# A change to a kernel

A Trainium2 kernel in raw Bass. Each change is traced through the code before it is run; then its result is given, and at the end why.

## The inputs

From the reference program:

~~~python
kernel_name = 'mk_vit_tower_d1_tok_img512_r4_a38f97'
~~~

The reference program's inputs, by name, type and shape:

~~~text
x: float32 [128, 64, 64, 3]
L0_tok_conv_w: float32 [16, 16, 15, 128]
L0_tok_conv_b: float32 [128]
L0_tok_gamma: float32 [128]
L0_tok_beta: float32 [128]
L0_tok_dense_w: float32 [128, 128]
L0_tok_dense_b: float32 [128]
L0_attn_wq: float32 [128, 128]
L0_attn_bq: float32 [128]
L0_attn_wk: float32 [128, 128]
L0_attn_bk: float32 [128]
L0_attn_wv: float32 [128, 128]
L0_attn_bv: float32 [128]
L0_attn_wg: float32 [128, 128]
L0_attn_bg: float32 [128]
L0_ffn_gate_w: float32 [64, 128]
L0_ffn_w1: float32 [64, 128, 64]
L0_ffn_w3: float32 [64, 128, 64]
L0_ffn_w2: float32 [64, 64, 128]
L0_ffn_sw1: float32 [128, 128]
L0_ffn_sw3: float32 [128, 128]
L0_ffn_sw2: float32 [128, 128]
~~~

## The kernel

This version passes the check below. Parts that the changes do not touch are left out, as marked.

~~~python
from contextlib import ExitStack
import numpy as np
import concourse.bass as bass
from concourse import mybir
F32 = mybir.dt.float32
BF16 = mybir.dt.bfloat16
I32 = mybir.dt.int32
U32 = mybir.dt.uint32
ALU = mybir.AluOpType
ACT = mybir.ActivationFunctionType
AX = mybir.AxisListType
P = 128
IMAGES, SIDE, CH = 128, 64, 3
PATCH = 16
GRID = SIDE // PATCH
T = GRID * GRID
TOKENS = IMAGES * T
NT = TOKENS // P
TG = 4
NG = NT // TG
GN = TG * P
TS = 2
NS = NT // TS
GB = IMAGES // NG
KP = PATCH * PATCH * CH
NCH = KP // P
NL = 3
HC = NCH // NL
EDGE = PATCH * CH
# ... lines 30 to 35 stand in the diff
HID = 64
BLK = 128
EG = 4
NEG = NE // EG
# ... lines 40 to 49 stand in the diff
    center = ident - np.float32(1.0 / P)
    gam = (1.0 - 2.0 ** (-5.0 - np.arange(HEADS, dtype=np.float32))).astype(np.float32)
    j, i = np.arange(P)[:, None], np.arange(P)[None, :]
    keep = (j // T == i // T) & (j >= i)
    decay = np.zeros((P, HEADS, P), np.float32)
# ... lines 55 to 57 left out
    before = (j < i).astype(np.float32)
    expert = np.broadcast_to(np.arange(NE, dtype=np.float32), (P, NE))
    left = np.broadcast_to(NE - np.arange(NE, dtype=np.float32), (P, NE))
# ... lines 61 to 63 left out
NC_CONST = 3 * P + 2 * NE + QM + HEADS * P
def tower(nc, xp, xe, wp, we, sq, w13, w2, vecs, rows, cst, out):
    ctx = ExitStack()
    with ctx:
        def sb(name, shape, dt=F32):
            return ctx.enter_context(nc.sbuf_tensor(name, shape, dt))
        def sem(name):
            return ctx.enter_context(nc.semaphore(name))
        buf = nc.dram_tensor("expert_rows", (ROWS, P), F32, kind="Internal").ap()
        C = sb("C", [P, NC_CONST])
        ident = C[:, 0:P]
        center = C[:, P:2 * P]
        before_f = C[:, 2 * P:3 * P]
        expert = C[:, 3 * P:3 * P + NE]
        left = C[:, 3 * P + NE:3 * P + 2 * NE]
        head = C[:, 3 * P + 2 * NE:3 * P + 2 * NE + QM]
        decay = C[:, 3 * P + 2 * NE + QM:NC_CONST]
        V = sb("V", [P, 5])
        conv_b, gamma, beta, bq, bk = (V[:, n:n + 1] for n in range(5))
        R = sb("R", [P, 3 * P])
        vg_bias, dense_bias = R[:, 0:2 * P], R[:, 2 * P:3 * P]
        SQ = sb("SQ", [P, 8 * P + NE])
        dw, wq, wk, wvg, s1, s3, s2, gw = (SQ[:, a:b] for a, b in (
# ... lines 87 to 90 left out
        WP = late_half[:, 0:NCH * 5 * P].rearrange("p (l s c d) -> p l s c d", l=NL, s=5, c=HC)
        W = sb("W", [P, NCH, P])
        WE = sb("WE", [2 * EDGE, 2, P])
        gdw = sb("gdw", [P, P])
        WD = sb("WD", [P, P])
        betab = sb("betab", [P, P])
        cvec = sb("cvec", [P, P])
# ... lines 98 to 104 stand in the diff
        X = sb("X", [P, 2, NCH, GN])
# ... lines 106 to 138 stand in the diff
        xb = sb("xb", [P, NW + 1, EG, P])
        w13o = sb("w13o", [P, EG, P])
        w2o = sb("w2o", [P, EG, P])
        xbT = sb("xbT", [P, 2, EG, BLK])
        gs = sb("gs", [P, 2, EG * BLK])
# ... lines 144 to 147 left out
        ovv = sb("ovv", [P, NE])
        ovw = sb("ovw", [P, NE])
# ... lines 150 to 152 left out
        ovexp = sb("ovexp", [P, NOV], I32)
        ovm = sb("ovm", [P, NOV])
        ova = sb("ova", [P, NOV])
        ovc = sb("ovc", [P, 8])
        ovs = sb("ovs", [P, 1])
# ... lines 158 to 164 stand in the diff
        Y = bank[4:6]
        SH1, SH3 = CONV[:, 0:TS * P], CONV[:, TS * P:2 * TS * P]
        c_in, decay_in, v_in, r_in, sq_in, we_in = (sem(n) for n in (
# ... lines 168 to 188 stand in the diff
        dve_step, pool_step = sem("dve_step"), sem("pool_step")
        count_ps, list_ready = sem("count_ps"), sem("list_ready")
        xb_in = [sem(f"xb_in{n}") for n in range(NW + 1)]
        w13_in, w2_in = [sem(f"w13_in{n}") for n in range(NWL)], [sem(f"w2_in{n}") for n in range(NWL)]
        ow_in = sem("ow_in")
        xbT_ps, xbT_ready, gu_ps, gs_ready, hT_ready, ey_ps, ys_ready = (sem(n) for n in (
            "xbT_ps", "xbT_ready", "gu_ps", "gs_ready", "hT_ready", "ey_ps", "ys_ready"))
        put, put_over, put_late = [sem(f"put{n}") for n in range(NY)], sem("put_over"), sem("put_late")
        sh_ps, shg_ready, shT_ready, so_ps, so_ready = (sem(n) for n in (
            "sh_ps", "shg_ready", "shT_ready", "so_ps", "so_ready"))
        pr_in = [sem(f"pr_in{n}") for n in range(NS)]
# ... lines 200 to 207 left out
        def run_before(g):
            return g + 1 if g < OVER else g + 2
# ... lines 210 to 216 stand in the diff
        def first_blocks(g):
            return buf[g * EG * CAP:(g + 1) * EG * CAP].rearrange("(e s) w -> s e w", e=EG)[0:BLK]
        @block.sync
        def _(sp):
            def load_group(g):
                if g >= 2:
                    sp.wait_ge(conv_ps, g - 1)
# ... lines 224 to 228 left out
                sp.dma_start(XE[:, g % 2], xe[g]).then_inc(x_in[g % 2][NL], 16)
            load_group(0)
            sp.dma_start(WE[:, :, :], we.rearrange("(c k) d -> k c d", k=2 * EDGE)).then_inc(we_in, 16)
            sp.dma_start(V[:, :], vecs).then_inc(v_in, 16)
            sp.dma_start(SQ[:, :], sq).then_inc(sq_in, 16)
            sp.dma_start(C[:, 0:NC_CONST - HEADS * P], cst[:, 0:NC_CONST - HEADS * P]).then_inc(c_in, 16)
            sp.dma_start(R[:, :], rows.partition_broadcast(P)).then_inc(r_in, 16)
# ... lines 236 to 243 stand in the diff
                sp.dma_start(main[:, n * FILLR:(n + 1) * FILLR], fill[:, :, :]).then_inc(filled, 16)
            load_group(3)
            for n in range(SPARES):
                sp.dma_start(spare[:, n * FILLR:(n + 1) * FILLR], fill[:, :, :]).then_inc(spare_filled, 16)
            def load_weights():
                for n in range(NWL):
                    c = slice(n * WEX, (n + 1) * WEX)
                    sp.dma_start(EW[:, 0, c], w13[c].rearrange("e d n -> d e n")).then_inc(w13_in[n], 16)
                sp.wait_ge(w_ready, NL)
# ... lines 253 to 304 left out
        def _(pe):
            def conv(g, j):
# ... lines 307 to 318 left out
                mm = nc.tensor.matmul(CONV[:, :], w, x, start=(j == 0), stop=(j == NCH + 1))
                if j == NCH + 1:
                    mm.then_inc(conv_ps, 1)
            def embed(t):
                pe.wait_ge(yT_ready, t // TG + 1)
                if t >= 1:
                    pe.wait_ge(h_ready, t)
# ... lines 326 to 391 stand in the diff
                    pe.wait_ge(so_ready, p)
                x = x2T[:, p * TS:(p + 1) * TS].rearrange("p t n -> p (t n)")
                nc.tensor.matmul(SH1, s1, x, start=True, stop=True)
                nc.tensor.matmul(SH3, s3, x, start=True, stop=True).then_inc(sh_ps, 1)
            def shared_down(p):
                pe.wait_ge(shT_ready, p + 1)
                for n in range(TS):
                    mm = nc.tensor.matmul(SH1[:, n * P:(n + 1) * P], shT[:, n], s2, start=True, stop=True)
# ... lines 400 to 406 left out
            nc.tensor.matmul(VG[:, 0:P], betab[:, :], dw, start=True, stop=True).then_inc(wd_ps, 1)
            pe.wait_ge(wd_ready, 1)
            pe.wait_ge(cvec_ready, 1)
            def conv_step(i, n):
                g, j = (i + 1) // TG + 1, 2 * ((i + 1) % TG) + n
                if i == 0:
                    conv(g, n)
                if g < NG:
# ... lines 415 to 441 stand in the diff
                if not first:
                    pe.wait_ge(xbT_ready, q - back + 1)
                for e in range(EG):
                    mm = nc.tensor.transpose(XT[u][:, e * BLK:(e + 1) * BLK], xb[:, v, e], ident)
                mm.then_inc(xbT_ps, 1)
            def gate_up(q, u, w, first=False, back=2):
# ... lines 448 to 450 left out
                for e in range(EG):
                    mm = nc.tensor.matmul(GU[u][:, e * BLK:(e + 1) * BLK], w[:, e], xbT[:, u, e],
                                          start=True, stop=True)
                mm.then_inc(gu_ps, 1)
            def down(q, u, w, first=False, back=2):
# ... lines 456 to 458 left out
                for e in range(EG):
                    mm = nc.tensor.matmul(Y[u][:, e * P:(e + 1) * P], hT[HID:P, u, e], w[HID:P, e],
# ... lines 461 to 496 left out
        def _(act):
            def evac_y(g):
                act.wait_ge(conv_ps, g + 1)
                if g == 0:
                    act.wait_ge(v_in, 16)
                if g >= 2:
                    act.wait_ge(y_ps, TG * (g - 1))
# ... lines 504 to 539 stand in the diff
                    act.wait_ge(shT_ready, p)
                nc.scalar.activation(shg[:, :], SH1, ACT.Silu).then_inc(shg_ready, 1)
            evac_y(0)
# ... lines 543 to 559 stand in the diff
                    act.wait_ge(gu_ps, q - back + 1)
                nc.scalar.activation(xbT[:, u].rearrange("p e s -> p (e s)"), XT[u][:, :], ACT.Copy
                                     ).then_inc(xbT_ready, 1)
            def gate(q, u, v=0, first=False, back=2):
# ... lines 564 to 566 left out
                nc.scalar.activation(gs[HID:P, u], GU[u][0:HID, :], ACT.Silu).then_inc(gs_ready, 1)
# ... lines 568 to 580 left out
        def _(dve):
            steps = [0]
            def own(ins):
                steps[0] += 1
                ins.then_inc(dve_step, 1)
                dve.wait_ge(dve_step, steps[0])
            for n in range(NL):
# ... lines 588 to 590 left out
                for s in range(2, 5):
                    ins = nc.vector.tensor_tensor(W[:, c], W[:, c], WP[:, n, s], ALU.add)
# ... lines 593 to 600 left out
            dve.wait_ge(c_in, 16)
            nc.vector.tensor_copy(before[:, :], before_f).then_inc(before_ready, 1)
            nc.vector.tensor_scalar(bqm[:, :], head, bq, None, ALU.mult).then_inc(bqm_ready, 1)
            dve.wait_ge(r_in, 16)
            dve.wait_ge(wd_ps, 1)
            nc.vector.tensor_tensor(cvec[:, :], VG[:, 0:P], dense_bias, ALU.add).then_inc(cvec_ready, 1)
            def step(ins):
# ... lines 608 to 720 stand in the diff
                    dve.wait_ge(so_ps, p)
                nc.vector.tensor_tensor(shT[:, :].rearrange("p t n -> p (t n)"), SH3, shg[:, :],
                                        ALU.mult).then_inc(shT_ready, 1)
            def shared_add(p):
                dve.wait_ge(so_ps, p + 1)
# ... lines 726 to 743 stand in the diff
                own(nc.vector.max(ovl[:, 8 * n:8 * n + 8], src[:, :]))
                if n < NOV // 8 - 1:
                    own(nc.vector.match_replace(dst[:, :], ovl[:, 8 * n:8 * n + 8], src[:, :], 0.0))
            own(nc.vector.tensor_scalar(ovf[:, :], ovl[:, :], -1.0, float(NE), ALU.mult, ALU.add))
            nc.vector.tensor_scalar(ovm[:, :], ovl[:, :], 0.5, None, ALU.is_gt)
            own(nc.vector.tensor_scalar(ova[:, :], expert[:, 0:NOV], -1.0, -float(BLK), ALU.add, ALU.mult))
            own(nc.vector.tensor_tensor(ovm[:, :], ovm[:, :], ova[:, :], ALU.mult))
            own(nc.vector.scalar_tensor_tensor(out=ovm[:, :], in0=expert[:, 0:NOV], scalar=float(BLK),
                                               in1=ovm[:, :], op0=ALU.mult, op1=ALU.add))
            nc.vector.scalar_tensor_tensor(out=ovrow[:, :], in0=ovf[:, :], scalar=float(CAP),
                                           in1=ovm[:, :], op0=ALU.mult, op1=ALU.add)
            nc.vector.tensor_scalar(ovexp[:, :], ovf[:, :], float(NE - 1), None, ALU.min)
# ... lines 756 to 761 stand in the diff
                    dve.wait_ge(ey_ps, q - back + 1)
                nc.vector.tensor_tensor(hT[HID:P, u].rearrange("p e s -> p (e s)"), GU[u][HID:P, :],
                                        gs[HID:P, u], ALU.mult).then_inc(hT_ready, 1)
# ... lines 765 to 787 left out
            for p in range(NS):
                dve.wait_ge(pr_in[p], 16 * TOPK * TS)
                dve.wait_ge(so_ready, p + 1)
                for k in range(TOPK):
                    for t in range(p * TS, (p + 1) * TS):
                        ins = nc.vector.scalar_tensor_tensor(out=h[:, t], in0=pr[:, t, k], scalar=pw[:, t, k:k + 1],
# ... lines 794 to 796 left out
                    if k < TOPK - 1:
                        dve.wait_ge(dve_step, last)
                ins.then_inc(fin_ready, 1)
        @block.gpsimd
        def _(pool):
            steps = [0]
            def own(ins):
# ... lines 804 to 819 stand in the diff
                    pool.wait_ge(pos_ps, t - 1)
# ... lines 821 to 853 stand in the diff
            more = pool.value_load(ovn[0:1, 0:1], min_val=0, max_val=NOV // EG - 1)
            for n in range(MORE):
                with pool.If(more > n):
                    pool.wait_ge(put_over, 16 * EG * (n + 2))
            pool.wait_ge(put_over, 16 * EG)
# ... lines 859 to 871 stand in the diff
    import concourse.bacc as bacc
    from concourse.bass_utils import run_bass_kernel_spmd
    x = np.asarray(x)
    img = x.reshape(NG, GB, GRID, PATCH, GRID, PATCH, CH).transpose(0, 3, 5, 6, 2, 4, 1)
# ... lines 876 to 897 left out
    rows = np.concatenate([np.asarray(L0_attn_bv), np.asarray(L0_attn_bg), np.asarray(L0_tok_dense_b)])
# ... lines 899 to 910 left out
~~~

## The check

Each version is built for the chip and then run in the instruction-level simulator with its race detector on. The run must end, and the outputs must be finite and agree with the reference within bounds. A version can fail by a data race, a semaphore race, a deadlock, NaN or inf, wrong values, a read of memory that it has not written, or a refusal by the build. The simulator fills memory that was never written with NaN and refuses most reads of bytes that still belong to an earlier tile. The race detector takes semaphore waits and drains, with what follows from them, as order. Queue order serves between TensorE's matmuls and transposes, except in the row-tile case below; on another engine it does not order a compute instruction's write after an earlier compute instruction's read, whatever the distance. It also counts as data races, when nothing orders them, two engines on one PSUM bank and 32-partition quadrant, reads included; two matmuls from different row tiles of one tiling mode into one bank and quadrant; and two Pool instructions in which different Q7 cores both read or both write the same 16 partitions, the cores being counted from each operand's start partition. A wait on an engine's compute instruction covers its earlier compute instructions. Most reads of SBUF or PSUM bytes last written under another tensor's name are refused, padding included.

## Change 1, to the kernel above

~~~diff
--- before.py
+++ after.py
@@ -30,6 +30,9 @@
 HEADS = 8
 HD = P // HEADS
 QM = 4
+BP = 32
+TB = 64
+NTB = P // TB
 NE = 64
 TOPK = 2
 CAP = 256
@@ -40,10 +43,12 @@
 NOV = 32
 NWL = 4
 WEX = NE // NWL
-BIG = 1 << 20
 LN_TOK, LN = 1e-3, 1e-5
 ROUTE_SCALE = 2.5
-ROWS = NE * CAP + NOV * BLK
+SLOTS = NE * CAP + NOV * BLK
+DROP = SLOTS
+ROWS = SLOTS + P
+assert NE * CAP + TOKENS * TOPK <= DROP and CAP % P == 0
 assert (TOKENS * TOPK) // (BLK + 1) < NOV
 def constants():
     ident = np.eye(P, dtype=np.float32)
@@ -98,7 +103,10 @@
         bqm = sb("bqm", [P, QM])
         before = sb("before", [P, P], BF16)
         ones = sb("ones", [P, P], BF16)
-        mhalf = sb("mhalf", [P, 1])
+        mhalf = sb("mhalf", [P, 3])
+        bvg = sb("bvg", [P, 2 * P], BF16)
+        bpart = sb("bpart", [P, 3, 2 * P], BF16)
+        brest = sb("brest", [P, 2, 2 * P])
         FILLR = 16
         fill = late_half[:, NCH * 5 * P:NCH * 5 * P + FILLR * P].rearrange("p (r d) -> p r d", r=FILLR)
         XR = 8
@@ -106,33 +114,31 @@
         XE = sb("XE", [2 * EDGE, 2, 2, GN])
         yT = sb("yT", [P, 2, GN])
         h = sb("h", [P, NT, P])
-        x2T = sb("x2T", [P, NT, P])
-        st1, st2, st3 = (sb(f"st{n}", [P, 2, 6]) for n in (1, 2, 3))
-        mv1, mv2, mv3 = (sb(f"mv{n}", [P, 2, 2]) for n in (1, 2, 3))
-        ve1, ve2, ve3 = (sb(f"ve{n}", [P, 2, 1]) for n in (1, 2, 3))
-        rs1, rs2, rs3 = (sb(f"rs{n}", [P, 2, 1]) for n in (1, 2, 3))
+        xT = sb("xT", [P, NT + 2, P])
+        x2T, xnT = xT[:, 0:NT], xT[:, NT:NT + 2]
+        EPS, VE = sb("EPS", [P, 3]), sb("VE", [P, 3])
+        stats = sb("stats", [P, 3, 6])
+        MV = sb("MV", [P, 2, 3, 2])
+        RS = sb("RS", [P, 2, 3])
         xn = sb("xn", [P, 2, P])
-        xnT = sb("xnT", [P, 2, P])
         qm = sb("qm", [P, 2, QM, P])
-        kT = sb("kT", [P, 2, 2, P])
+        kT = sb("kT", [P, 2, P])
         vg = sb("vg", [P, 4, 2 * P])
         ST = sb("ST", [P, 2, HEADS, P])
         go = sb("go", [P, P])
         xrow = sb("xrow", [P, XR, P])
         pw = sb("pw", [P, NT, TOPK])
         th = sb("th", [P, 2, NE])
-        sg = sb("sg", [P, NE])
-        top = sb("top", [P, 8])
-        topi = sb("topi", [P, 8], U32)
-        idx = sb("idx", [P, 4, TOPK])
+        top = sb("top", [P, NT, 8])
+        topi = sb("topi", [P, NT, 8], U32)
         OH = sb("OH", [P, 4, TOPK, NE], BF16)
         acc = sb("acc", [P, 3, NE], BF16)
-        ssum = sb("ssum", [P, 1])
-        srec = sb("srec", [P, 1])
+        ssum = sb("ssum", [P, NT, 1])
+        srec = sb("srec", [P, NT, 1])
         mpos = sb("mpos", [P, TOPK, NE])
         pos = sb("pos", [P, TOPK])
-        over = sb("over", [P, TOPK])
-        place = sb("place", [P, TOPK])
+        over = sb("over", [P, NT, TOPK])
+        limit = sb("limit", [P, TOPK])
         slots = sb("slots", [P, TOPK, NT], U32)
         NW = 6
         NY = 4
@@ -158,7 +164,9 @@
         ovn = sb("ovn", [P, 1], I32)
         pr = X[:, :, :, :].rearrange("p a c n -> p (a c n)")[:, 0:NT * TOPK * P].rearrange(
             "p (t k d) -> p t k d", t=NT, k=TOPK)
-        bank = [ctx.enter_context(nc.psum_tensor(f"bank{n}", [P, 512], F32)) for n in range(8)]
+        bank = [ctx.enter_context(nc.psum_tensor(f"bank{n}", [P, 512], F32)) for n in range(5)]
+        S = ctx.enter_context(nc.psum_tensor("scores", [P, 2, 512], F32))
+        bank += [S[:, 0], S[:, 1], ctx.enter_context(nc.psum_tensor("bank7", [P, 512], F32))]
         CONV, A, TR, QK, VG, S0, S1, O = bank
         XT = A, S1
         GU = bank[2:4]
@@ -168,21 +176,21 @@
             "c_in", "decay_in", "v_in", "r_in", "sq_in", "we_in"))
         wp_in = [sem(f"wp_in{n}") for n in range(NL)]
         x_in = [[sem(f"x_in{n}_{part}") for part in range(NL + 1)] for n in range(2)]
-        filled_tile, filled, pr_zeroed = sem("filled_tile"), sem("filled"), sem("pr_zeroed")
-        spare_filled = sem("spare_filled")
-        ones_set, kT_zeroed = sem("ones_set"), sem("kT_zeroed")
+        filled_tile, filled = sem("filled_tile"), sem("filled")
+        spare_filled, drop_filled = sem("spare_filled"), sem("drop_filled")
+        ones_set, ST_zeroed = sem("ones_set"), sem("ST_zeroed")
         w_ready, wd_in_ready, wd_ps, wd_ready, cvec_ready, bqm_ready, before_ready = (sem(n) for n in (
             "w_ready", "wd_in_ready", "wd_ps", "wd_ready", "cvec_ready", "bqm_ready", "before_ready"))
         conv_ps, yT_ready = sem("conv_ps"), sem("yT_ready")
-        y_ps, ystat, r1_ready, h_ready, hstat, r2_ready = (sem(n) for n in (
-            "y_ps", "ystat", "r1_ready", "h_ready", "hstat", "r2_ready"))
-        xn_ready, xnT_ps, xnT_ready = sem("xn_ready"), sem("xnT_ps"), sem("xnT_ready")
+        y_ps, ystat, h_ready, hstat, rs_ready, bvg_ready = (sem(n) for n in (
+            "y_ps", "ystat", "h_ready", "hstat", "rs_ready", "bvg_ready"))
+        xn_ready, turned, xT_ready = sem("xn_ready"), sem("turned"), sem("xT_ready")
         qk_ps, vg_ps, qk_ready, vg_ready, g_ready = (sem(n) for n in (
             "qk_ps", "vg_ps", "qk_ready", "vg_ready", "g_ready"))
-        s_ps, st_ready, av_ps, av_read, h2stat, r3_ready, h2_ready = (sem(n) for n in (
-            "s_ps", "st_ready", "av_ps", "av_read", "h2stat", "r3_ready", "h2_ready"))
-        xf_ready, x2T_ps, x2T_ready, lg_ps, th_ready, oh_ready = (sem(n) for n in (
-            "xf_ready", "x2T_ps", "x2T_ready", "lg_ps", "th_ready", "oh_ready"))
+        s_ps, st_ready, av_ps, av_read, h2stat, h2_ready = (sem(n) for n in (
+            "s_ps", "st_ready", "av_ps", "av_read", "h2stat", "h2_ready"))
+        xf_ready, lg_ps, th_ready, oh_ready = (sem(n) for n in (
+            "xf_ready", "lg_ps", "th_ready", "oh_ready"))
         acc_ready, pos_ps, pos_read, slot_ready = (sem(n) for n in (
             "acc_ready", "pos_ps", "pos_read", "slot_ready"))
         sent = [sem(f"sent{n}") for n in range(XR)]
@@ -210,7 +218,10 @@
         def stores(i):
             return len(range(i % NY, min(i, OVER), NY))
         MORE = NOV // EG - 1
-        LAST = NT + 5
+        LAST = NT + 4
+        FIRST2, LAST2 = 1, NT + 2
+        def turns(i):
+            return min(max(i - FIRST2 + 1, 0), LAST2 - FIRST2 + 1)
         FILLS = NE * CAP // P // FILLR
         SPARES = NOV * BLK // P // FILLR
         assert FILLS * FILLR * P == NE * CAP and SPARES * FILLR * P == NOV * BLK
@@ -236,8 +247,9 @@
             load_group(1)
             sp.dma_start(decay, cst[:, NC_CONST - HEADS * P:]).then_inc(decay_in, 16)
             sp.wait_ge(filled_tile, 1)
+            sp.dma_start(buf[SLOTS:ROWS], fill[:, 0]).then_inc(drop_filled, 16)
             main = buf[0:NE * CAP].rearrange("(p r) w -> p r w", p=P)
-            spare = buf[NE * CAP:].rearrange("(p r) w -> p r w", p=P)
+            spare = buf[NE * CAP:SLOTS].rearrange("(p r) w -> p r w", p=P)
             for n in range(FILLS):
                 if n == 3:
                     load_group(2)
@@ -326,66 +338,68 @@
                 y = yT[:, t // TG % 2, t % TG * P:(t % TG + 1) * P]
                 nc.tensor.transpose(A[:, 0:P], y, ident)
                 nc.tensor.matmul(A[:, P:2 * P], y, WD[:, :], start=True, stop=True).then_inc(y_ps, 1)
-            def turn_xn(t):
-                pe.wait_ge(xn_ready, t + 1)
-                if t >= 4:
-                    pe.wait_ge(x2T_ready, t - 3)
-                nc.tensor.transpose(TR[:, 0:P], xn[:, t % 2], ident).then_inc(xnT_ps, 1)
+            def turn(i):
+                a, f = 0 <= i - 1 < NT, 0 <= i - 3 < NT
+                if i > FIRST2:
+                    pe.wait_ge(xT_ready, turns(i - 1))
+                if i - 4 >= 0:
+                    pe.wait_ge(th_ready, i - 3)
+                if f:
+                    pe.wait_ge(xf_ready, i - 2)
+                    mm = nc.tensor.transpose(TR[:, 0:P], xrow[:, (i - 3) % XR], ident)
+                if a:
+                    pe.wait_ge(xn_ready, i)
+                    mm = nc.tensor.transpose(TR[:, P:2 * P], xn[:, (i - 1) % 2], ident)
+                mm.then_inc(turned, 1)
             def project(t):
-                pe.wait_ge(xnT_ready, t + 1)
+                pe.wait_ge(xT_ready, turns(t + 1))
                 if t >= 1:
                     pe.wait_ge(qk_ready, t)
                 nc.tensor.matmul(QK[:, 0:P], wq, xnT[:, t % 2], start=True, stop=True)
                 nc.tensor.matmul(QK[:, P:2 * P], wk, xnT[:, t % 2], start=True, stop=True).then_inc(qk_ps, 1)
                 if t >= 1:
                     pe.wait_ge(vg_ready, t)
-                nc.tensor.matmul(VG[:, 0:2 * P], xnT[:, t % 2], wvg, start=True, stop=True).then_inc(vg_ps, 1)
+                    pe.wait_ge(g_ready, t)
+                else:
+                    pe.wait_ge(bvg_ready, 1)
+                    pe.wait_ge(ones_set, 1)
+                nc.tensor.matmul(VG[:, 0:2 * P], xnT[:, t % 2], wvg, start=True, stop=False)
+                nc.tensor.matmul(VG[:, 0:2 * P], ones[0:3 * BP, :], bvg[0:3 * BP, :], start=False, stop=True
+                                 ).then_inc(vg_ps, 1)
             def scores(t):
                 pe.wait_ge(qk_ready, t + 1)
                 if t >= 1:
-                    pe.wait_ge(st_ready, 2 * t)
-                for n, s in enumerate((S0, S1)):
-                    mm = nc.tensor.matmul(s[:, :], kT[:, t % 2, n], qm[:, t % 2].rearrange("p a i -> p (a i)"),
-                                          start=True, stop=True)
+                    pe.wait_ge(st_ready, NTB * t)
+                for c in range(NTB):
+                    for n in range(2):
+                        rows, toks = slice(n * P // 2, (n + 1) * P // 2), slice(c * TB, (c + 1) * TB)
+                        mm = nc.tensor.matmul(S[toks, n, 0:QM * TB], kT[rows, t % 2, toks], qm[rows, t % 2, :, toks],
+                                              start=True, stop=True)
                 mm.then_inc(s_ps, 1)
-            def attend(t, n):
-                if n == 0:
-                    pe.wait_ge(vg_ready, t + 1)
-                    if t >= 2:
-                        pe.wait_ge(th_ready, t - 1)
-                pe.wait_ge(st_ready, 2 * t + n + 1)
-                for hh in range(n * QM, (n + 1) * QM):
+            def attend(t):
+                pe.wait_ge(vg_ready, t + 1)
+                pe.wait_ge(st_ready, NTB * (t + 1))
+                if t >= 2:
+                    pe.wait_ge(pos_read, t - 1)
+                for hh in range(HEADS):
                     mm = nc.tensor.matmul(O[:, hh * HD:(hh + 1) * HD], ST[:, t % 2, hh],
                                           vg[:, t % 4, hh * HD:(hh + 1) * HD], start=True, stop=True)
-                if n == 1:
-                    mm.then_inc(av_ps, 1)
+                mm.then_inc(av_ps, 1)
             def places(t):
                 pe.wait_ge(oh_ready, t + 1)
                 if t == 0:
                     pe.wait_ge(before_ready, 1)
                     pe.wait_ge(ones_set, 1)
-                if t >= 1:
-                    pe.wait_ge(acc_ready, t)
-                pe.wait_ge(av_read, min(t + 3, NT))
-                pe.wait_ge(th_ready, t + 1)
+                pe.wait_ge(acc_ready, t + 1)
+                pe.wait_ge(av_read, min(t + 2, NT))
                 for k in range(TOPK):
-                    mm = nc.tensor.matmul(O[:, 0:NE], before[:, :], OH[:, t % 4, k],
-                                          start=(k == 0), stop=(t == 0 and k == TOPK - 1))
-                if t >= 1:
-                    mm = nc.tensor.matmul(O[:, 0:NE], ones[:, :], acc[:, t % 3], start=False, stop=True)
-                mm.then_inc(pos_ps, 1)
-            def turn_xf(t):
-                pe.wait_ge(xf_ready, t + 1)
-                pe.wait_ge(xnT_ready, min(t + 4, NT))
-                nc.tensor.transpose(TR[:, 0:P], xrow[:, t % XR], ident).then_inc(x2T_ps, 1)
+                    nc.tensor.matmul(O[:, 0:NE], before[:, :], OH[:, t % 4, k], start=(k == 0), stop=False)
+                nc.tensor.matmul(O[:, 0:NE], ones[:, :], acc[:, t % 3], start=False, stop=True).then_inc(pos_ps, 1)
             def logits(t):
-                pe.wait_ge(x2T_ready, t + 1)
-                if t >= 1:
-                    pe.wait_ge(pos_read, t)
-                pe.wait_ge(av_read, min(t + 2, NT))
-                nc.tensor.matmul(O[:, 0:NE], x2T[:, t], gw, start=True, stop=True).then_inc(lg_ps, 1)
+                pe.wait_ge(xT_ready, turns(t + 3))
+                nc.tensor.matmul(TR[:, 0:NE], x2T[:, t], gw, start=True, stop=True).then_inc(lg_ps, 1)
             def shared_up(p):
-                pe.wait_ge(x2T_ready, TS * (p + 1))
+                pe.wait_ge(xT_ready, turns(TS * (p + 1) + 2))
                 if p == 0:
                     pe.wait_ge(yT_ready, NG)
                 else:
@@ -415,27 +429,23 @@
                     conv(g, j)
             embed(0)
             for i in range(LAST):
+                if 0 <= i - 3 < NT:
+                    attend(i - 3)
+                conv_step(i, 0)
+                if 0 <= i - 4 < NT:
+                    places(i - 4)
                 if 0 <= i - 2 < NT:
                     scores(i - 2)
-                if 0 <= i - 4 < NT:
-                    turn_xf(i - 4)
-                if 0 <= i - 3 < NT:
-                    attend(i - 3, 0)
+                conv_step(i, 1)
+                if FIRST2 <= i <= LAST2:
+                    turn(i)
+                if i + 1 < NT:
+                    embed(i + 1)
                 if 0 <= i - 1 < NT:
                     project(i - 1)
                 if 0 <= i - 3 < NT:
-                    attend(i - 3, 1)
-                conv_step(i, 0)
-                if i < NT:
-                    turn_xn(i)
-                if 0 <= i - 5 < NT:
-                    places(i - 5)
-                if i + 1 < NT:
-                    embed(i + 1)
-                conv_step(i, 1)
-                if 0 <= i - 4 < NT:
-                    logits(i - 4)
-            pe.wait_ge(acc_ready, NT)
+                    logits(i - 3)
+            pe.wait_ge(acc_ready, NT + 1)
             pe.wait_ge(pos_read, NT)
             nc.tensor.matmul(O[:, 0:NE], ones[:, :], acc[:, NT % 3], start=True, stop=True).then_inc(count_ps, 1)
             def turn_rows(q, u, v=0, first=False, back=2):
@@ -504,36 +514,41 @@
                 nc.scalar.activation(yT[:, g % 2].rearrange("d (b p) -> d b p", p=T),
                                      CONV[:, :].rearrange("d (p b) -> d b p", p=T),
                                      ACT.Identity, bias=conv_b).then_inc(yT_ready, 1)
-            def evac_xn(t):
-                act.wait_ge(xnT_ps, t + 1)
-                if t >= 2:
-                    act.wait_ge(vg_ps, t - 1)
-                nc.scalar.activation(xnT[:, t % 2], TR[:, 0:P], ACT.Copy).then_inc(xnT_ready, 1)
+            def evac_turned(i):
+                act.wait_ge(turned, turns(i))
+                a, f = 0 <= i - 1 < NT, 0 <= i - 3 < NT
+                if a and i - 3 >= 0:
+                    act.wait_ge(vg_ps, i - 2)
+                if a and f:
+                    first, second = i - 3, NT + (i - 1) % 2
+                    out, src = xT[:, first:second + 1:second - first], TR[:, 0:2 * P].rearrange("p (k n) -> p k n", k=2)
+                elif a:
+                    out, src = xnT[:, (i - 1) % 2], TR[:, P:2 * P]
+                else:
+                    out, src = x2T[:, i - 3], TR[:, 0:P]
+                nc.scalar.activation(out, src, ACT.Copy).then_inc(xT_ready, 1)
             def evac_qk(t):
                 act.wait_ge(qk_ps, t + 1)
                 if t == 0:
                     act.wait_ge(bqm_ready, 1)
-                    act.wait_ge(kT_zeroed, 1)
                 if t >= 2:
                     act.wait_ge(s_ps, t - 1)
                 for m in range(QM):
                     nc.scalar.activation(qm[:, t % 2, m], QK[:, 0:P], ACT.Identity,
                                          bias=bqm[:, m:m + 1], scale=head[:, m:m + 1])
-                for n in range(2):
-                    own = slice(n * P // 2, (n + 1) * P // 2)
-                    ins = nc.scalar.activation(kT[own, t % 2, n], QK[own, P:2 * P], ACT.Identity, bias=bk[own])
-                ins.then_inc(qk_ready, 1)
-            def gates(t):
-                act.wait_ge(vg_ready, t + 1)
-                nc.scalar.activation(vg[:, t % 4, P:2 * P], vg[:, t % 4, P:2 * P], ACT.Silu).then_inc(g_ready, 1)
-            def evac_xf(t):
-                act.wait_ge(x2T_ps, t + 1)
-                nc.scalar.activation(x2T[:, t], TR[:, 0:P], ACT.Copy).then_inc(x2T_ready, 1)
+                nc.scalar.activation(kT[:, t % 2], QK[:, P:2 * P], ACT.Identity, bias=bk).then_inc(qk_ready, 1)
+            def evac_vg(t):
+                act.wait_ge(vg_ps, t + 1)
+                if t >= 4:
+                    act.wait_ge(av_ps, t - 3)
+                    act.wait_ge(av_read, t - 3)
+                nc.scalar.activation(vg[:, t % 4, 0:P], VG[:, 0:P], ACT.Copy).then_inc(vg_ready, 1)
+                nc.scalar.activation(vg[:, t % 4, P:2 * P], VG[:, P:2 * P], ACT.Silu).then_inc(g_ready, 1)
             def tanhs(t):
                 act.wait_ge(lg_ps, t + 1)
                 if t >= 2:
                     act.wait_ge(oh_ready, t - 1)
-                nc.scalar.activation(th[:, t % 2], O[:, 0:NE], ACT.Tanh, scale=0.5).then_inc(th_ready, 1)
+                nc.scalar.activation(th[:, t % 2], TR[:, 0:NE], ACT.Tanh, scale=0.5).then_inc(th_ready, 1)
             def shared_gate(p):
                 act.wait_ge(sh_ps, p + 1)
                 if p >= 1:
@@ -543,17 +558,15 @@
             act.wait_ge(wd_ps, 1)
             nc.scalar.activation(WD[:, :], QK[:, 0:P], ACT.Copy).then_inc(wd_ready, 1)
             for i in range(LAST):
-                if 0 <= i - 4 < NT:
-                    evac_xf(i - 4)
-                if 0 <= i - 1 < NT:
-                    evac_qk(i - 1)
-                    gates(i - 1)
-                if i < NT:
-                    evac_xn(i)
+                if 0 <= i - 2 < NT:
+                    evac_qk(i - 2)
+                    evac_vg(i - 2)
                 if i % TG == 2 and i // TG + 1 < NG:
                     evac_y(i // TG + 1)
-                if 0 <= i - 4 < NT:
-                    tanhs(i - 4)
+                if FIRST2 <= i <= LAST2:
+                    evac_turned(i)
+                if 0 <= i - 3 < NT:
+                    tanhs(i - 3)
             def evac_rows(q, u, v=0, first=False, back=2):
                 act.wait_ge(xbT_ps, q + 1)
                 if not first:
@@ -608,113 +621,77 @@
                 steps[0] += 1
                 ins.then_inc(dve_step, 1)
                 return steps[0]
-            def head_steps(i):
-                y, c = i < NT, 0 <= i - 5 < NT
-                t, u = i, i - 5
-                if y:
-                    dve.wait_ge(y_ps, t + 1)
-                    y1 = step(nc.vector.bn_stats(st1[:, t % 2], A[:, 0:P]))
-                if c:
-                    dve.wait_ge(th_ready, u + 1)
-                    c1 = step(nc.vector.tensor_scalar(sg[:, :], th[:, u % 2], 0.5, 0.5, ALU.mult, ALU.add))
-                if y:
-                    dve.wait_ge(dve_step, y1)
-                    nc.vector.bn_aggr(mv1[:, t % 2], st1[:, t % 2]).then_inc(ystat, 1)
-                if c:
-                    dve.wait_ge(dve_step, c1)
-                    c2 = step(nc.vector.max(top[:, :], sg[:, :]))
-                    dve.wait_ge(dve_step, c2)
-                    c3 = step(nc.vector.max_index(topi[:, :], top[:, :], sg[:, :]))
-                    c6 = step(nc.vector.tensor_scalar(ssum[:, :], top[:, 0:1], top[:, 1:2], 1e-20,
-                                                      ALU.add, ALU.add))
-                    dve.wait_ge(dve_step, c3)
-                    c4 = step(nc.vector.tensor_copy(idx[:, u % 4], topi[:, 0:TOPK]))
-                    dve.wait_ge(dve_step, c6)
-                    c7 = step(nc.vector.reciprocal(srec[:, :], ssum[:, :]))
-                    if u >= 4:
-                        dve.wait_ge(pos_ps, u - 3)
-                        dve.wait_ge(acc_ready, u - 3)
-                    dve.wait_ge(dve_step, c4)
-                    nc.vector.tensor_tensor(OH[:, u % 4], expert.unsqueeze(1).broadcast_to([P, TOPK, NE]),
-                                            idx[:, u % 4].unsqueeze(2).broadcast_to([P, TOPK, NE]),
-                                            ALU.is_equal).then_inc(oh_ready, 1)
-                    dve.wait_ge(dve_step, c7)
-                    nc.vector.tensor_scalar(pw[:, u], top[:, 0:TOPK], srec[:, 0:1], ROUTE_SCALE,
-                                            ALU.mult, ALU.mult)
-                if y:
-                    dve.wait_ge(r1_ready, t + 1)
-                    if t == 0:
-                        dve.wait_ge(cvec_ready, 1)
-                    nc.vector.scalar_tensor_tensor(out=h[:, t], in0=A[:, P:2 * P], scalar=rs1[:, t % 2],
-                                                   in1=cvec[:, :], op0=ALU.mult, op1=ALU.add).then_inc(h_ready, 1)
-                if y:
-                    dve.wait_ge(h_ready, t + 1)
-                    h2 = step(nc.vector.bn_stats(st2[:, t % 2], h[:, t]))
-                if y:
-                    dve.wait_ge(dve_step, h2)
-                    nc.vector.bn_aggr(mv2[:, t % 2], st2[:, t % 2]).then_inc(hstat, 1)
-            def middle_steps(i):
-                a, f = 0 <= i - 3 < NT, 0 <= i - 5 < NT
-                t, u = i - 3, i - 5
-                if a:
-                    dve.wait_ge(av_ps, t + 1)
-                    dve.wait_ge(g_ready, t + 1)
-                    nc.vector.tensor_tensor(go[:, :], O[:, 0:P], vg[:, t % 4, P:2 * P], ALU.mult
-                                            ).then_inc(av_read, 1)
-                if a:
-                    dve.wait_ge(av_read, t + 1)
-                    nc.vector.tensor_tensor(h[:, t], h[:, t], go[:, :], ALU.add).then_inc(h2_ready, 1)
-                if f:
-                    dve.wait_ge(pos_ps, u + 1)
-                    nc.vector.tensor_tensor(mpos[:, :, :], O[:, 0:NE].unsqueeze(1).broadcast_to([P, TOPK, NE]),
-                                            OH[:, u % 4], ALU.mult).then_inc(pos_read, 1)
-                if f:
-                    dve.wait_ge(pos_read, u + 1)
-                    f2 = step(nc.vector.tensor_reduce(pos[:, :], mpos[:, :, :], AX.X, ALU.add))
-                if a:
-                    dve.wait_ge(h2_ready, t + 1)
-                    a3 = step(nc.vector.bn_stats(st3[:, t % 2], h[:, t]))
-                if f:
-                    dve.wait_ge(dve_step, f2)
-                    step(nc.vector.tensor_scalar(over[:, :], pos[:, :], CAP - 0.5, float(BIG),
-                                                 ALU.is_gt, ALU.mult))
-                    f4 = step(nc.vector.scalar_tensor_tensor(out=place[:, :], in0=idx[:, u % 4],
-                                                             scalar=float(CAP), in1=pos[:, :],
-                                                             op0=ALU.mult, op1=ALU.add))
-                if a:
-                    dve.wait_ge(dve_step, a3)
-                    nc.vector.bn_aggr(mv3[:, t % 2], st3[:, t % 2]).then_inc(h2stat, 1)
-                if f:
-                    dve.wait_ge(dve_step, f4)
-                    nc.vector.tensor_tensor(slots[:, :, u], over[:, :], place[:, :], ALU.add).then_inc(slot_ready, 1)
-            def bias_vg(t):
-                dve.wait_ge(vg_ps, t + 1)
+            def y_stats(t):
+                dve.wait_ge(y_ps, t + 1)
+                if t == 0:
+                    dve.wait_ge(ones_set, 1)
+                s = step(nc.vector.bn_stats(stats[:, 0], A[:, 0:P]))
+                dve.wait_ge(dve_step, s)
+                nc.vector.bn_aggr(MV[:, t % 2, 0], stats[:, 0]).then_inc(ystat, 1)
+            def choose(t):
+                dve.wait_ge(th_ready, t + 1)
+                s = step(nc.vector.max(top[:, t], th[:, t % 2]))
+                dve.wait_ge(dve_step, s)
+                s = step(nc.vector.max_index(topi[:, t], top[:, t], th[:, t % 2]))
                 if t >= 4:
-                    dve.wait_ge(av_ps, t - 3)
-                nc.vector.tensor_tensor(vg[:, t % 4], VG[:, 0:2 * P], vg_bias, ALU.add).then_inc(vg_ready, 1)
-            def norm_h(t):
-                dve.wait_ge(r2_ready, t + 1)
+                    dve.wait_ge(pos_ps, t - 3)
+                    dve.wait_ge(acc_ready, t - 2)
+                dve.wait_ge(dve_step, s)
+                nc.vector.tensor_tensor(OH[:, t % 4], expert.unsqueeze(1).broadcast_to([P, TOPK, NE]),
+                                        topi[:, t, 0:TOPK].unsqueeze(2).broadcast_to([P, TOPK, NE]),
+                                        ALU.is_equal).then_inc(oh_ready, 1)
+            def attended(t):
+                dve.wait_ge(av_ps, t + 1)
+                dve.wait_ge(g_ready, t + 1)
+                nc.vector.tensor_tensor(go[:, :], O[:, 0:P], vg[:, t % 4, P:2 * P], ALU.mult).then_inc(av_read, 1)
+                dve.wait_ge(av_read, t + 1)
+                dve.wait_ge(xn_ready, t + 1)
+                nc.vector.tensor_tensor(h[:, t], h[:, t], go[:, :], ALU.add).then_inc(h2_ready, 1)
+                dve.wait_ge(h2_ready, t + 1)
+                s = step(nc.vector.bn_stats(stats[:, 2], h[:, t]))
                 if t >= 2:
-                    dve.wait_ge(xnT_ps, t - 1)
-                nc.vector.tensor_scalar(xn[:, t % 2], h[:, t], mv2[:, t % 2, 0:1], rs2[:, t % 2],
-                                        ALU.subtract, ALU.mult).then_inc(xn_ready, 1)
-            def norm_h2(t):
-                dve.wait_ge(r3_ready, t + 1)
-                if t >= XR:
-                    dve.wait_ge(sent[t % XR], 16 * TOPK * (t // XR))
-                    dve.wait_ge(x2T_ps, t - XR + 1)
-                nc.vector.tensor_scalar(xrow[:, t % XR], h[:, t], mv3[:, t % 2, 0:1], rs3[:, t % 2],
-                                        ALU.subtract, ALU.mult).then_inc(xf_ready, 1)
+                    dve.wait_ge(xf_ready, t - 1)
+                dve.wait_ge(dve_step, s)
+                nc.vector.bn_aggr(MV[:, (t + 3) % 2, 2], stats[:, 2]).then_inc(h2stat, 1)
+            def place(t):
+                s = step(nc.vector.tensor_scalar(limit[:, :], topi[:, t, 0:TOPK], float(CAP), CAP - 0.5,
+                                                 ALU.mult, ALU.add))
+                dve.wait_ge(pos_ps, t + 1)
+                nc.vector.tensor_tensor(mpos[:, :, :], O[:, 0:NE].unsqueeze(1).broadcast_to([P, TOPK, NE]),
+                                        OH[:, t % 4], ALU.mult).then_inc(pos_read, 1)
+                dve.wait_ge(pos_read, t + 1)
+                s = step(nc.vector.tensor_reduce(pos[:, :], mpos[:, :, :], AX.X, ALU.add))
+                dve.wait_ge(dve_step, s)
+                s = step(nc.vector.tensor_tensor(over[:, t], pos[:, :], limit[:, :], ALU.is_gt))
+                dve.wait_ge(dve_step, s)
+                nc.vector.scalar_tensor_tensor(out=slots[:, :, t], in0=over[:, t], scalar=float(DROP), in1=pos[:, :],
+                                               op0=ALU.mult, op1=ALU.max).then_inc(slot_ready, 1)
+            def embedded(t):
+                dve.wait_ge(rs_ready, t + 1)
+                if t == 0:
+                    dve.wait_ge(cvec_ready, 1)
+                nc.vector.scalar_tensor_tensor(out=h[:, t], in0=A[:, P:2 * P], scalar=RS[:, t % 2, 0:1],
+                                               in1=cvec[:, :], op0=ALU.mult, op1=ALU.add).then_inc(h_ready, 1)
+                dve.wait_ge(h_ready, t + 1)
+                s = step(nc.vector.bn_stats(stats[:, 1], h[:, t]))
+                if t >= 2:
+                    dve.wait_ge(xn_ready, t - 1)
+                dve.wait_ge(dve_step, s)
+                nc.vector.bn_aggr(MV[:, (t + 1) % 2, 1], stats[:, 1]).then_inc(hstat, 1)
             def decay_scores(t):
                 dve.wait_ge(s_ps, t + 1)
                 if t == 0:
                     dve.wait_ge(decay_in, 16)
+                    dve.wait_ge(ST_zeroed, 1)
                 if t >= 2:
                     dve.wait_ge(av_ps, t - 1)
-                for n, s in enumerate((S0, S1)):
+                for c in range(NTB):
+                    toks = slice(c * TB, (c + 1) * TB)
                     nc.vector.tensor_tensor(
-                        ST[:, t % 2, n * QM:(n + 1) * QM].rearrange("p a i -> p (a i)"), s[:, :],
-                        decay[:, n * 512:(n + 1) * 512], ALU.mult).then_inc(st_ready, 1)
+                        ST[toks, t % 2, :, toks].rearrange("p (n m) i -> p n m i", m=QM),
+                        S[toks, :, 0:QM * TB].rearrange("p n (m i) -> p n m i", m=QM),
+                        decay[toks].rearrange("p (n m i) -> p n m i", n=2, m=QM)[:, :, :, toks],
+                        ALU.mult).then_inc(st_ready, 1)
             def shared_hidden(p):
                 dve.wait_ge(shg_ready, p + 1)
                 if p >= 1:
@@ -726,18 +703,22 @@
                 hp = h[:, p * TS:(p + 1) * TS].rearrange("p t n -> p (t n)")
                 nc.vector.tensor_tensor(hp, SH1, hp, ALU.add).then_inc(so_ready, 1)
             for i in range(LAST):
-                head_steps(i)
+                if i < NT:
+                    y_stats(i)
+                if 0 <= i - 4 < NT:
+                    choose(i - 4)
+                if 0 <= i - 3 < NT:
+                    attended(i - 3)
+                if 0 <= i - 4 < NT:
+                    place(i - 4)
+                if i < NT:
+                    embedded(i)
                 if 0 <= i - 2 < NT:
                     decay_scores(i - 2)
-                if i < NT:
-                    norm_h(i)
-                if 0 <= i - 1 < NT:
-                    bias_vg(i - 1)
-                middle_steps(i)
-                if 0 <= i - 3 < NT:
-                    norm_h2(i - 3)
             dve.wait_ge(count_ps, 1)
-            own(nc.vector.scalar_tensor_tensor(out=ovv[:, :], in0=O[:, 0:NE], scalar=BLK + 0.5, in1=left,
+            own(nc.vector.scalar_tensor_tensor(out=ovw[:, :], in0=expert, scalar=-float(CAP), in1=O[:, 0:NE],
+                                               op0=ALU.mult, op1=ALU.add))
+            own(nc.vector.scalar_tensor_tensor(out=ovv[:, :], in0=ovw[:, :], scalar=BLK + 0.5, in1=left,
                                                op0=ALU.is_gt, op1=ALU.mult))
             for n in range(NOV // 8):
                 src, dst = (ovv, ovw) if n % 2 == 0 else (ovw, ovv)
@@ -756,6 +737,16 @@
             own(nc.vector.tensor_scalar(ovc[:, :], ovl[:, ::EG], 0.5, None, ALU.is_gt))
             own(nc.vector.tensor_reduce(ovs[:, :], ovc[:, 1:], AX.X, ALU.add))
             nc.vector.tensor_copy(ovn[:, :], ovs[:, :]).then_inc(list_ready, 1)
+            chosen = top[:, :, 0:TOPK]
+            own(nc.vector.tensor_scalar(chosen, chosen, 0.5, 0.5, ALU.mult, ALU.add))
+            own(nc.vector.scalar_tensor_tensor(out=ssum[:, :, :], in0=top[:, :, 0:1], scalar=1e-20,
+                                               in1=top[:, :, 1:2], op0=ALU.add, op1=ALU.add))
+            own(nc.vector.reciprocal(srec[:, :, :], ssum[:, :, :]))
+            own(nc.vector.scalar_tensor_tensor(out=pw[:, :, :], in0=chosen, scalar=ROUTE_SCALE,
+                                               in1=srec[:, :, :].broadcast_to([P, NT, TOPK]),
+                                               op0=ALU.mult, op1=ALU.mult))
+            own(nc.vector.scalar_tensor_tensor(out=pw[:, :, :], in0=over[:, :, :], scalar=0.5, in1=pw[:, :, :],
+                                               op0=ALU.is_lt, op1=ALU.mult))
             def hidden(q, u, v=0, first=False, back=2):
                 dve.wait_ge(gs_ready, q + 1)
                 if not first:
@@ -804,16 +795,51 @@
                 steps[0] += 1
                 ins.then_inc(pool_step, 1)
                 pool.wait_ge(pool_step, steps[0])
-            pool.memset(kT[:, :, :, :], 0.0).then_inc(kT_zeroed, 1)
             pool.memset(fill[:, :, :], 0.0).then_inc(filled_tile, 1)
+            pool.memset(ST[:, :, :, :], 0.0).then_inc(ST_zeroed, 1)
             pool.memset(mhalf[:, :], -0.5)
-            pool.memset(acc[:, 0], 0.0)
+            pool.memset(MV[:, :, :, :], 1.0)
+            pool.memset(EPS[:, 0:1], LN_TOK)
+            pool.memset(EPS[:, 1:3], LN)
             own(pool.memset(ones[:, :], 1.0))
             pool.sem_inc(ones_set, 1)
-            def rstd(t, stat, eps, mv, ve, rs, ready):
-                pool.wait_ge(stat, t + 1)
-                own(pool.tensor_scalar(ve[:, t % 2], mv[:, t % 2, 1:2], 1.0, eps, ALU.mult, ALU.add))
-                pool.tensor_tensor(rs[:, t % 2], ve[:, t % 2], mhalf[:, :], ALU.pow).then_inc(ready, 1)
+            pool.wait_ge(c_in, 16)
+            pool.tensor_scalar(acc[:, 0], expert, CAP / P, None, ALU.mult).then_inc(acc_ready, 1)
+            pool.memset(bvg[:, :], 0.0)
+            pool.wait_ge(r_in, 16)
+            own(pool.tensor_copy(bpart[:, 0], vg_bias))
+            own(pool.tensor_tensor(brest[:, 0], vg_bias, bpart[:, 0], ALU.subtract))
+            own(pool.tensor_copy(bpart[:, 1], brest[:, 0]))
+            own(pool.tensor_tensor(brest[:, 1], brest[:, 0], bpart[:, 1], ALU.subtract))
+            own(pool.tensor_copy(bpart[:, 2], brest[:, 1]))
+            for n in range(3):
+                own(pool.tensor_copy(bvg[n * BP:n * BP + 1], bpart[n * BP:n * BP + 1, n]))
+            pool.sem_inc(bvg_ready, 1)
+            def rstd(i):
+                if i < NT:
+                    pool.wait_ge(ystat, i + 1)
+                if 0 <= i - 1 < NT:
+                    pool.wait_ge(hstat, i)
+                if 0 <= i - 3 < NT:
+                    pool.wait_ge(h2stat, i - 2)
+                if 2 <= i < NT + 2:
+                    pool.wait_ge(h_ready, i - 1)
+                own(pool.tensor_tensor(VE[:, :], MV[:, i % 2, :, 1], EPS[:, :], ALU.add))
+                own(pool.tensor_tensor(RS[:, i % 2], VE[:, :], mhalf[:, :], ALU.pow))
+                pool.sem_inc(rs_ready, 1)
+            def norm_h(t):
+                if t >= 2:
+                    pool.wait_ge(turned, turns(t - 1))
+                b = (t + 1) % 2
+                pool.tensor_scalar(xn[:, t % 2], h[:, t], MV[:, b, 1, 0:1], RS[:, b, 1:2],
+                                   ALU.subtract, ALU.mult).then_inc(xn_ready, 1)
+            def norm_h2(t):
+                if t >= XR:
+                    pool.wait_ge(sent[t % XR], 16 * TOPK * (t // XR))
+                    pool.wait_ge(turned, turns(t - XR + 3))
+                b = (t + 3) % 2
+                pool.tensor_scalar(xrow[:, t % XR], h[:, t], MV[:, b, 2, 0:1], RS[:, b, 2:3],
+                                   ALU.subtract, ALU.mult).then_inc(xf_ready, 1)
             def accumulate(t):
                 pool.wait_ge(oh_ready, t + 1)
                 if t >= 2:
@@ -821,33 +847,28 @@
                 own(pool.tensor_tensor(acc[:, (t + 1) % 3], acc[:, t % 3], OH[:, t % 4, 0], ALU.add))
                 pool.tensor_tensor(acc[:, (t + 1) % 3], acc[:, (t + 1) % 3], OH[:, t % 4, 1], ALU.add
                                    ).then_inc(acc_ready, 1)
-                pool.wait_ge(acc_ready, t + 1)
+                pool.wait_ge(acc_ready, t + 2)
             def send(t, k):
                 pool.wait_ge(slot_ready, t + 1)
                 pool.wait_ge(xf_ready, t + 1)
                 if t == 0:
                     pool.wait_ge(filled, 16 * FILLS)
+                    pool.wait_ge(drop_filled, 16)
                 pool.indirect_dma_start(
                     buf, bass.IndirectOffsetOnAxis(ap=slots[:, k, t:t + 1], axis=0),
-                    xrow[:, t % XR], None, bounds_check=NE * CAP - 1, oob_is_err=False
-                ).then_inc(sent[t % XR], 16)
+                    xrow[:, t % XR], None).then_inc(sent[t % XR], 16)
             for i in range(LAST):
-                if i < NT:
-                    rstd(i, ystat, LN_TOK, mv1, ve1, rs1, r1_ready)
-                if 0 <= i - 6 < NT:
-                    send(i - 6, 0)
-                if 0 <= i - 5 < NT:
-                    accumulate(i - 5)
-                if i < NT:
-                    rstd(i, hstat, LN, mv2, ve2, rs2, r2_ready)
-                if 0 <= i - 6 < NT:
-                    send(i - 6, 1)
+                if 0 <= i - 4 < NT:
+                    accumulate(i - 4)
+                if i <= LAST2:
+                    rstd(i)
                 if 0 <= i - 3 < NT:
-                    rstd(i - 3, h2stat, LN, mv3, ve3, rs3, r3_ready)
-            for k in range(TOPK):
-                send(NT - 1, k)
-            pool.wait_ge(conv_ps, NG)
-            pool.memset(pr[:, :, :, :], 0.0).then_inc(pr_zeroed, 1)
+                    norm_h2(i - 3)
+                if 0 <= i - 1 < NT:
+                    norm_h(i - 1)
+                if 0 <= i - 4 < NT:
+                    for k in range(TOPK):
+                        send(i - 4, k)
             for q in range(OVER):
                 pool.wait_ge(ys_ready, q + 1)
                 pool.dma_start(first_blocks(group(q)), ys[:, q % NY]).then_inc(put[q % NY], 16)
@@ -859,13 +880,12 @@
             pool.wait_ge(put_late, 16 * (NB - 1 - OVER))
             for z in range(NY):
                 pool.wait_ge(put[z], 16 * stores(NY * NB + z))
-            pool.wait_ge(pr_zeroed, 1)
+            pool.wait_ge(conv_ps, NG)
             for t in range(NT):
                 for k in range(TOPK):
                     pool.indirect_dma_start(
                         pr[:, t, k], None, buf,
-                        bass.IndirectOffsetOnAxis(ap=slots[:, k, t:t + 1], axis=0),
-                        bounds_check=NE * CAP - 1, oob_is_err=False).then_inc(pr_in[t // TS], 16)
+                        bass.IndirectOffsetOnAxis(ap=slots[:, k, t:t + 1], axis=0)).then_inc(pr_in[t // TS], 16)
 def kernel(x, L0_tok_conv_w, L0_tok_conv_b, L0_tok_gamma, L0_tok_beta, L0_tok_dense_w, L0_tok_dense_b,
            L0_attn_wq, L0_attn_bq, L0_attn_wk, L0_attn_bk, L0_attn_wv, L0_attn_bv, L0_attn_wg, L0_attn_bg,
            L0_ffn_gate_w, L0_ffn_w1, L0_ffn_w3, L0_ffn_w2, L0_ffn_sw1, L0_ffn_sw3, L0_ffn_sw2):
~~~

### Trace

**Step 1. Inventory, hunk by hunk.**
- Constants: BP=32, TB=64, NTB=2. BIG goes; DROP=SLOTS=20480, ROWS=20608.
- SBUF: mhalf is widened; bvg, bpart and brest are added.
- SBUF: x2T and xnT become views of xT. EPS, VE, stats, MV and RS replace the per-norm tensors. kT shrinks; top, topi, ssum, srec and over become per tile; limit is new.
- PSUM: banks 5 and 6 become one tensor S.
- Semaphores: turned, xT_ready, rs_ready, bvg_ready, ST_zeroed and drop_filled come in.
- Helpers: LAST=20, FIRST2=1, LAST2=18, turns(i).
- SP: the drop rows are filled from fill[:, 0]; spare ends at SLOTS.
- PE: turn, project with a bias matmul, tiled scores, attend, places, logits into TR, and a new order.
- ACT: evac_turned, evac_qk, evac_vg, tanhs from TR.
- DVE: y_stats, choose, attended, place, embedded, blocked decay_scores; count correction; late weights.
- Pool: setup, merged rstd, both norms, sends without a bounds check, no zeroing of pr.

**Step 2. Space and names.** PSUM is 5+2+1 = 8 banks. XT[1] and Y[1] are slices of S, so their bytes keep one name. SBUF gains bvg 512, bpart 1536 and brest 2048 bytes, less 1024 for kT, plus about 1 KiB of small tensors. Growth is small, and the total cannot be formed from the printed lines.

**Step 3. Row numbers.** acc[:,0] holds expert·2, and ones over 128 partitions turns that into 256e. The largest bf16 entry is 126 plus at most 16 tiles, 142, which is exact below 256. `places(t)` yields 256e+rank. `limit` is 256e+255.5, so rank 256 is the first over it. The slot is max(over·20480, pos), with pos below 63·256+4096=20224, so DROP wins exactly when over is 1. The final count subtracts 256e through `ovw` before comparing with 128.5. This agrees with the old arithmetic. DROP rows are filled before the first send (`drop_filled`, 16), and pw is multiplied by `over < 0.5`, so a dropped row contributes a finite zero. Could several dropped rows collide in buf[DROP]? Only with more than 256 tokens on one expert, where the mean is 4096/64=64. That is a small residual risk. The sends omit `spare_filled`, but no computed row lies in the spare region: kept ranks stay below 16384.

**Step 4. Scores as 64×64 tiles.** For c, n: lhsT `kT[rows, t%2, toks]` is K=64, M=64; the moving operand has 4·64=256 columns; the output is `S[toks, n, 0:256]`. Do two row tiles meet in one bank? Row tile n always goes to bank 5+n; within a bank, c=0 and c=1 use the same row tile and different quadrants. No collision. Masks select head n·4+m inside half n, so zero-padding kT is unnecessary. The output names 256 columns where the moving operand names [4,64]; the counts agree, and the Trainium skill does not say that dimensions must match. Images are 16 tokens, so none crosses a 64-token boundary.

**Step 5. ST.** decay_scores reads three free dimensions (n step 512, m, i) across two banks, which the Trainium skill's advanced-details page permits for reads. tensor_tensor takes 3-D patterns. Only decay is an SBUF input, so no unlike-quadrant pair arises. Off-diagonal blocks are zeroed by Pool and covered by `ST_zeroed`. Two increments per tile match `NTB * t` and `NTB * (t + 1)`. ST reuse waits for av_ps t−1.

**Step 6. Bias matmul.** bvg is zeroed, then rows 0, 32 and 64 receive three bf16 parts. The one-partition copies start at 32 and 64, so the cores differ from those of the full writes; every copy follows an `own` wait, which covers the memset too. ones[0:96] times bvg[0:96] sums the parts. The group is start=True/stop=False, then start=False/stop=True, in one bank. project(0) waits bvg_ready and ones_set; cvec's read of VG finished under cvec_ready.

**Step 7. TR bank.** At i=4: turn waits xT_ready turns(3)=3 and th_ready 1, so evac_turned(3) and tanhs(0) have read. logits(1) waits turns(4)=4 before overwriting columns 0:64. At i=18, th_ready 15 covers tanhs(14). In the token loop only ACT reads the bank. evac_turned(3) picks xT indices 0 and 16; evac_turned(16) picks 13 and 17, via 13:18:4. Both are pairs in the order of the TR halves. xnT reuse waits vg_ps i−2. shared_up(0) needs tile 1, evacuated at i=4, and turns(4) is what it asks for.

**Step 8. O bank.** attend(1), at i=4, has no pos_read wait. Does it overwrite columns that attended(0) still reads? `st_ready` ≥ 4 is decay_scores(1), later on DVE than attended(0), so the wait covers it. For t=2, pos_read 1 covers place(0). places(0) waits av_read 2; places(15) waits 16. The count matmul waits pos_read 16 and acc_ready 17, which also orders tanhs(15) and decay_scores(15) before the expert phase reuses TR and S1.

**Step 9. MV, RS, VE.** rstd(i) reads MV[i%2] after ystat i+1, hstat i, h2stat i−2. y_stats(i) overwrites what rstd(i−2) read; embedded(i−2) waited rs_ready i−1. embedded(t) waits xn_ready t−1 and attended(t) waits xf_ready t−1, covering the norms. For the early columns the memset to 1.0 is ordered by ones_set, and reads by rstd(1) and rstd(2) precede attended through rs_ready. Pool's own reads of RS by the norms come before a later RS write: the `own` on VE stands between and covers them. RS column 0 waits h_ready i−1, for embedded(i−2). norm_h(t) uses slot (t+1)%2, norm_h2(t) slot (t+3)%2, both matching rstd's iteration.

**Step 10. Other reuse.** vg[t%4] waits av_ps and av_read t−3. xn waits turns(t−1), the turn of tile t−2. xrow waits turns(t−5) and 32 on sent for t=8. OH waits pos_ps t−3 and acc_ready t−2, which is accumulate(t−4). acc waits pos_ps t−1. go, pos, limit, mpos and stats each have an intervening DVE self-wait. h is added only after xn_ready. topi, uint32, converts on load like any stream and equals small integers exactly.

**Step 11. Deadlock.** Middle trip, i=8: attend(5) needs trip 7's products. DVE choose(4) needs tanhs(4), trip 7. Pool accumulate(4) needs choose(4). places(4) needs attended(5), which needs attend(5). scores(6) needs evac_qk(6), first on ACT. rstd(8) needs y_stats(8), embedded(7), attended(5). norms then feed turn(8); embedded(8) frees embed(9); project(7) needs evac_vg(6); logits(5) needs evac_turned(8). No back edge. First trip: y_stats(0) needs embed(0), done before the loop. evac_y(1), at i=2, needs conv(1), issued before turn(2). Fills need conv_ps 1, 2, reached before send(0). Last trip, i=19: places(15), place(15), send(15) close.

**Step 12. Tail.** pw is computed over top (tanh values, mapped by 0.5x+0.5 before the sum), each operation self-waited. Tanh order equals sigmoid order save at rounding ties. pr is wholly written by gathers, after conv_ps 4, so the removed zeroing leaves nothing unwritten. Expert-phase waits on sent and spare_filled are partly left out.

**Step 13. Weighing.** No fault was found. The riskiest access is attend(1) on O, closed by `pe.wait_ge(st_ready, NTB * (t + 1))`. Remaining doubt lies with the builder's view of the [4,64] operand, with drop-row collisions and with unseen lines. The forecast is a pass.

Verdict before the run: it passes the check (chance of passing: 82 in 100).

### Result

The version passed the check. It also gave the right result on a Trainium2 chip.

## Why change 1 passed

A near version failed with a data race:

~~~text
RaceCondition: Single-core race (core 0)
WRITE(MV) without proper synchronization with prior op WRITE(MV) which is Pool instruction #8, but this WRITE is only synchronized with Pool instructions through #4.
Prior Instruction I-4569 :  PL Memset out=[dt.float32@MV_set:[[12, 128], [1, 12]]] mode=Const constant=1065353216 
Current Instruction I-3560 : DVE BNStatsAggregate wait:S[dve_step]>=10 out=[dt.float32@MV_set:[[12, 128], [1, 2]]] in=[dt.float32@stats_set:[[18, 128], [1, 6]]]  update:S[ystat]++1
~~~

From that version to this one:

~~~diff
--- before.py
+++ after.py
@@ -624,4 +624,6 @@
             def y_stats(t):
                 dve.wait_ge(y_ps, t + 1)
+                if t == 0:
+                    dve.wait_ge(ones_set, 1)
                 s = step(nc.vector.bn_stats(stats[:, 0], A[:, 0:P]))
                 dve.wait_ge(dve_step, s)
~~~

The change makes Pool set all of `MV` with `pool.memset(MV[:, :, :, :], 1.0)`, while DVE writes the same tensor through `bn_aggr`, first in `y_stats(0)`. Two engines write the same bytes, so only a semaphore orders them. The closing lines are `if t == 0: dve.wait_ge(ones_set, 1)` in `y_stats`: Pool raises `ones_set` by `pool.sem_inc(ones_set, 1)` after `own(pool.memset(ones[:, :], 1.0))`, which makes Pool wait for that memset and stands behind the `MV` memset, and a wait on an engine's compute instruction covers its earlier compute instructions.

The near version lacks exactly those two lines. Its message names the pair: the Pool Memset I-4569, constant 1065353216 (1.0 in fp32), and DVE BNStatsAggregate I-3560, which writes two elements of `MV_set` and increments `ystat`. The `MV` memset is the fourth of the printed Pool memsets, so the #8 of the message is not the printed count, and the printed lines do not show its offset; the message says that DVE was synchronized only through #4. Without the wait, a late memset could overwrite the mean and variance of tile 0. The rule comes from the message and the stated check; the skill's overview likewise says that engines are ordered only by semaphores. The near version's effect on a chip is not run.

The trace in hindsight. The forecast was right. Step 9 decided it: "the memset to 1.0 is ordered by ones_set" is the very order that the near version lacks, though the trace ranked attend(1) on `O` as riskiest. Step 8's closing line for that holds: `st_ready` ≥ 4 is reached by decay_scores(1) at DVE trip 3, and attended(0) also stands in trip 3, ahead of it.

Step 3 says "That is a small residual risk" of several dropped rows that meet in buf[DROP]: they can meet only with more than 256 tokens on one expert, as it says, and such rows get weight 0 by `over < 0.5`, so the values are not at risk. Its numbers recount: 126+16=142, 63·256+4096=20224, below 20480. The average of 64 rests on 2048·2/64.

The result settles the doubt over the [4,64] operand. Step 12 leaned on left-out lines.

To carry over. When a change adds a one-time memset on one engine to a tensor that another engine then writes, look for a semaphore wait ahead of that engine's first write, not only ahead of the first read.
